# A change to a kernel

A Trainium2 kernel in raw Bass. Each change is traced through the code before it is run; then its result is given, and at the end why.

## The inputs

From the reference program:

~~~python
kernel_name = 'mk_gps_d2_gnn_r16_2d9c27'
~~~

The reference program's inputs, by name, type and shape:

~~~text
x: float32 [625, 1024]
src: int32 [20625]
dst: int32 [20625]
edge_type_8: int32 [20625]
L0_gnn_weight: float32 [8, 1024, 1024]
L0_gnn_root: float32 [1024, 1024]
L0_gnn_bias: float32 [1024]
L0_gnn_w_gate: float32 [2048, 1024]
L0_gnn_b_gate: float32 [1024]
L0_mix_W_qkv: float32 [3072, 1024]
L0_mix_b_qkv: float32 [3072]
L0_mix_W_proj: float32 [1024, 1024]
L0_mix_b_proj: float32 [1024]
L0_mix_proj_mat: float32 [64, 64]
L0_ffn_ln_g: float32 [1024]
L0_ffn_ln_b: float32 [1024]
L0_ffn_w1: float32 [256, 1024]
L0_ffn_w2: float32 [1024, 256]
L1_gnn_W: float32 [1024, 1024]
L1_gnn_b: float32 [1024]
L1_mix_Wq: float32 [1024, 1024]
L1_mix_bq: float32 [1024]
L1_mix_Wk: float32 [1024, 1024]
L1_mix_bk: float32 [1024]
L1_mix_Wv: float32 [1024, 1024]
L1_mix_bv: float32 [1024]
L1_mix_Wo: float32 [1024, 1024]
L1_mix_bo: float32 [1024]
L1_mix_P: float32 [64, 64]
L1_ffn_Wg_s: float32 [128, 1024]
L1_ffn_Wu_s: float32 [128, 1024]
L1_ffn_Wd_s: float32 [1024, 128]
L1_ffn_Wg: float32 [8, 128, 1024]
L1_ffn_Wu: float32 [8, 128, 1024]
L1_ffn_Wd: float32 [8, 1024, 128]
L1_ffn_Wr: float32 [8, 1024]
L1_ffn_rb: float32 [8]
~~~

## The kernel

This version passes the check below. Parts that the changes do not touch are left out, as marked.

~~~python
import itertools
import numpy as np
import concourse.bass as bass
from concourse import mybir
from concourse.alu_op_type import AluOpType as ALU
F32 = mybir.dt.float32
F32R = mybir.dt.float32r
F16 = mybir.dt.float16
BF16 = mybir.dt.bfloat16
I32 = mybir.dt.int32
I16 = mybir.dt.int16
U16 = mybir.dt.uint16
ACT = mybir.ActivationFunctionType
AX = mybir.AxisListType
NODES, D = 625, 1024
P, T = 125, 5
KT = D // 128
# ... lines 18 to 38 left out
NST = 4
NSL = 8
B_PRE0, B_PROJ0, B_PRE1, B_PROJ1, NBIAS = 0, 10, 12, 20, 22
def build(nc, a, out):
    PE, DVE, ALE, POOL, SP = nc.tensor, nc.vector, nc.scalar, nc.gpsimd, nc.sync
    sems = {}
    def S(name):
        if name not in sems:
            sems[name] = nc.alloc_semaphore(name)
        return sems[name]
# ... lines 49 to 54 left out
    def at(name, shape, dt, offset):
        return nc.alloc_sbuf_tensor_at(name, shape, dt, offset=offset)
    R_STREAM = region(NST * 2048 + 2 * NSL * 2048)
    R_XT = region(2 * KT * NP2 * 4)
    R_A = region(50176)
    R_XN = region(2 * T * D * 2)
    R_NAT = region(T * D * 4)
    R_RING = region(T * 2048)
    R_EXTRA = region(20480)
    R_CONST = region(6144)
    R_SMALL = region(2560)
    R_KV = region(1184)
    w_stage = at("w_stage", [128, NST, 512], F32, R_STREAM)
    w_hi = at("w_hi", [128, NSL, 512], F32R, R_STREAM + NST * 2048)
    w_lo = at("w_lo", [128, NSL, 512], F32R, R_STREAM + NST * 2048 + NSL * 2048)
    xt_hi = at("xt_hi", [128, KT, NP2], F32R, R_XT)
    xt_lo = at("xt_lo", [128, KT, NP2], F32R, R_XT + KT * NP2 * 4)
    xn_hi = at("xn_hi", [P, T, D], F16, R_XN)
    xn_lo = at("xn_lo", [P, T, D], F16, R_XN + T * D * 2)
    nat = at("nat", [P, T, D], F32, R_NAT)
    ring = at("ring", [P, T, 512], F32, R_RING)
    ps = nc.alloc_psum_tensor("ps", [128, 8, 512], F32)
    cpl = [R_CONST]
    def const(name, shape, dt):
        o = cpl[0]
        n = int(np.prod(shape[1:])) * mybir.dt.size(dt)
        cpl[0] += n + (-n) % 32
        assert cpl[0] <= R_CONST + 6144
        return at(name, shape, dt, o)
    ident = const("ident", [128, 128], F32)
    ident16 = const("ident16", [128, 128], BF16)
    iota1_16 = const("iota1_16", [128, NP2], F16)
    ones16 = const("ones16", [128, 128], F16)
    ones = const("ones", [128, 128], F32)
    ones_b = const("ones_b", [128, 1], BF16)
    zero = const("zero", [128, 1], F32)
    R_EARLY = cpl[0]
    iota_i = const("iota_i", [128, NP2], I16)
    iota16 = const("iota16", [128, NP2], F16)
    ltri = const("ltri", [128, 128], F32)
    spl = [R_SMALL]
    def small(name, shape, dt):
        o = spl[0]
        n = int(np.prod(shape[1:])) * mybir.dt.size(dt)
        spl[0] += n + (-n) % 32
        assert spl[0] <= R_SMALL + 2560, name
        return at(name, shape, dt, o)
    stats = small("stats", [P, T, 2, 6], F32)
    mv = small("mv", [P, T, 2], F32)
    va = small("va", [P, T], F32)
# ... lines 105 to 111 stand in the diff
    rgam = small("rgam", [128, 2], F32)
    qcur = small("qcur", [128, 1], I32)
    qcand = small("qcand", [128, 1], I32)
    q_rank, q_cand, q_took, q_top, q_part = (
        small(n, [128, 1], F32) for n in ("q_rank", "q_cand", "q_took", "q_top", "q_part"))
    qs = small("qs", [128, 1], F32)
    p_iota = small("p_iota", [128, 1], F32)
    p_iota_i = small("p_iota_i", [128, 1], I32)
    qrs = small("qrs", [128, 1], F32)
    pre = nc.dram_tensor("pre", [G_PRE0, T, P, 512], F32, kind="Internal").ap()
    ao_dram = nc.dram_tensor("ao_dram", [P, T, D], F32, kind="Internal").ap()
    lanes = {"pe": PE, "dve": DVE, "act": ALE}
    phase_no = [0]
    def meet():
        phase_no[0] += 1
        for n, e in lanes.items():
            e.drain().then_inc(S("ph_" + n), 1)
        for n, e in lanes.items():
            for o in lanes:
                if o != n:
                    e.wait_ge(S("ph_" + o), phase_no[0])
    seq = {}
    def nxt(name, by=1):
        seq[name] = seq.get(name, 0) + by
        return seq[name]
    def sig(ins, name):
        ins.then_inc(S(name), 1)
        return (name, nxt(name))
    def dma(dst, src, name, eng=None):
        (eng or ALE).dma_start(dst, src).then_inc(S(name), 16)
        return (name, nxt(name, 16))
    def dma_after(mark, dst, src, name):
        ALE.wait_ge(S(mark[0]), mark[1])
        return dma(dst, src, name)
    def wait(eng, *marks):
        for name, v in marks:
            eng.wait_ge(S(name), v)
    stream = a["stream"]
    def load_chunk(c, q, shift=0):
        SP.wait_ge(S("split_done"), c + 1)
        SP.dma_start(w_stage[:, q % NST, :],
                     stream[bass.ds(c + shift, 1)].rearrange("a p f -> p (a f)")).then_inc(S(f"landed{q % NST}"), 16)
# ... lines 154 to 158 left out
    AHEAD = NST + NSL - 2
    C_REL, C_PROJ, C_GATE, C_L1 = 80, 208, 224, 240
    L1_ORDER = (2, 4, 6, 3, 5, 7, 0, 1)
    def load_x(eng, m):
        eng.dma_start(nat[:, m, :], a["x"][m * P:(m + 1) * P, :]).then_inc(S(f"ld_x{m}"), 16)
# ... lines 164 to 167 left out
    for c in range(NST):
        load_chunk(c, c)
    for c in range(NST, NSL):
        load_chunk(c, c)
    for nm, dst in (("src", ed_src), ("dst", ed_dst), ("typ", ed_typ)):
        SP.dma_start(dst[:], a[nm].rearrange("(p c) -> p c", c=EC)).then_inc(S("ld_edges"), 16)
    SP.wait_ge(S("bd_zero"), 1)
    for i in range(2):
        SP.dma_start(bd[64 * i:64 * i + 64, 64 * i:64 * i + 64], a["pm0"]).then_inc(S("ld_bd"), 16)
    load_rounds(NSL, C_REL)
    for c in range(C_REL, C_REL + AHEAD):
        load_chunk(c, c % NSL, KT * G_PROJ)
    POOL.iota(iota_i[:], pattern=[[1, NP2]], base=0, channel_multiplier=0)
    POOL.iota(p_iota_i[:], pattern=[[0, 1]], base=0, channel_multiplier=1)
    POOL.memset(ident[:], 0.0)
    POOL.memset(ones[:], 1.0)
    POOL.memset(zero[:], 0.0)
    POOL.drain()
    POOL.affine_select(out=ident[:], in_=ident[:], compare_op=ALU.not_equal, fill=1.0, base=0,
                       pattern=[[-1, 128]], channel_multiplier=1)
    POOL.affine_select(out=ltri[:], in_=ones[:], compare_op=ALU.is_gt, fill=0.0, base=0,
                       pattern=[[1, 128]], channel_multiplier=-1)
    POOL.drain().then_inc(S("consts"), 1)
    POOL.sem_inc(S("split_done"), NST)
    POOL.wait_ge(S("ld_x2"), 16)
    for m in (3, 4):
        load_x(POOL, m)
    def split_chunk(c, q, turn):
        POOL.wait_ge(S(f"landed{q % NST}"), 16 * turn)
        POOL.wait_ge(S("w_used"), c + 1)
        POOL.tensor_tensor(w_hi[:, q, :], w_stage[:, q % NST, :], zero[:].to_broadcast([128, 512]),
                           ALU.add).then_inc(S("hi_done"), 1)
        POOL.wait_ge(S("hi_done"), c + 1)
        POOL.tensor_tensor(w_lo[:, q, :], w_stage[:, q % NST, :], w_hi[:, q, :].bitcast(F32),
                           ALU.subtract).then_inc(S("split_done"), 1)
    def split_rounds(first, last):
        with POOL.Fori(first // NSL, last // NSL) as i:
            for q in range(NSL):
                split_chunk(i * NSL + q, q, 2 * i + q // NST + 1)
    C_HAND, C_BACK = 32, 86
    def split_low(c, q):
        POOL.wait_ge(S("hi_done"), c + 1)
        POOL.tensor_tensor(w_lo[:, q, :], w_stage[:, q % NST, :], w_hi[:, q, :].bitcast(F32),
                           ALU.subtract).then_inc(S("split_done"), 1)
    for c in range(NSL):
        split_low(c, c)
    POOL.wait_ge(S("split_done"), NST + C_BACK)
# ... lines 215 to 221 stand in the diff
        split_chunk(c, c % NSL, c // NST + 1)
    def split_act(c):
        ALE.wait_ge(S(f"landed{c % NST}"), 16 * (c // NST + 1))
        ALE.wait_ge(S("w_used"), c + 1)
        ALE.activation(w_hi[:, c % NSL, :], w_stage[:, c % NST, :], ACT.Copy).then_inc(S("hi_done"), 1)
    def split_dve(c):
        DVE.wait_ge(S("hi_done"), c + 1)
        DVE.tensor_tensor(w_lo[:, c % NSL, :], w_stage[:, c % NST, :], w_hi[:, c % NSL, :].bitcast(F32),
                          ALU.subtract).then_inc(S("split_done"), 1)
    PE.sem_inc(S("w_used"), NSL)
    DVE.wait_ge(S("consts"), 1)
    DVE.tensor_copy(iota16[:], iota_i[:])
    DVE.tensor_scalar(iota1_16[:], iota_i[:], 1.0, None, ALU.add)
    DVE.tensor_copy(p_iota[:], p_iota_i[:])
    DVE.tensor_copy(ident16[:], ident[:])
    DVE.memset(ones16[:], 1.0)
    DVE.memset(ones_b[:], 1.0)
    done = {"chunks": 0, "groups": 0}
    DVE.sem_inc(S("bank_free"), T)
    def stats_tile(src, m, halves_=(0, 1)):
        for h in halves_:
            DVE.bn_stats(stats[:, m, h, :], src[:, m, h * 512:(h + 1) * 512])
    def stats_finish():
        DVE.drain()
        for m in range(T):
            DVE.bn_aggr(mv[:, m, :], stats[:, m, :, :])
        DVE.drain()
        DVE.tensor_scalar(va[:], mv[:, :, 1], 1e-5, None, ALU.add)
        mk = sig(DVE.drain(), "dve_step")
        wait(ALE, mk)
        mk = sig(ALE.activation(t5[:], va[:], ACT.Sqrt), "act_step")
        wait(DVE, mk)
        newton_rsqrt()
    def ln_tile(src, dst, m):
        return DVE.tensor_scalar(dst[:, m, :], src[:, m, :], mv[:, m, 0:1], rs[:, m:m + 1], ALU.subtract, ALU.mult)
    def ln_split(src, dst):
        stats_finish()
        low = {}
        def lower(m):
            b = 2 * (m % 4)
            wait(DVE, high[m])
            for j in range(2):
                t_ = DVE.tensor_tensor(xt_lo[:, 4 * j:4 * j + 4, m * P:(m + 1) * P], bank_view(b + j),
                                       xt_hi[:, 4 * j:4 * j + 4, m * P:(m + 1) * P].bitcast(F32), ALU.subtract)
# ... lines 266 to 287 left out
    def newton_rsqrt():
        DVE.reciprocal(rs[:], t5[:])
        DVE.drain()
        DVE.tensor_tensor(t5[:], rs[:], rs[:], ALU.mult)
# ... lines 292 to 296 left out
        DVE.tensor_tensor(rs[:], rs[:], t5[:], ALU.mult)
# ... lines 298 to 301 left out
    def transpose_split(src, width, nk, hi, lo):
        free = []
        for k in range(nk):
# ... lines 305 to 315 left out
            DVE.tensor_tensor(lo[0:width, k, 0:C1], ps[0:width, b, 0:C1],
                              hi[0:width, k, 0:C1].bitcast(F32), ALU.subtract)
            free.append(sig(DVE.tensor_tensor(lo[0:width, k, C1:NODES], ps[0:width, b + 1, 0:C2],
                                              hi[0:width, k, C1:NODES].bitcast(F32), ALU.subtract), "tr_lo"))
# ... lines 320 to 323 left out
    def dense_pe(g, c0, g0, extra_wait=None, between=None):
        for k in range(KT):
            if extra_wait:
                extra_wait(k)
            PE.wait_ge(S("split_done"), NST + c0 + g * KT + k + 1)
# ... lines 329 to 339 left out
    def dense_pe_rows(g, c0, g0):
        for m in range(T):
            PE.wait_ge(S("bank_free"), (g + g0) * T + m + 1)
            for k in range(KT):
                if m == 0:
                    PE.wait_ge(S("split_done"), NST + c0 + g * KT + k + 1)
# ... lines 346 to 356 left out
    def dense_to_pre(groups, bias0, side):
# ... lines 358 to 362 left out
        def load_bias(g):
            ALE.wait_ge(S("bank_free"), (g + g0) * T + T)
            ALE.dma_start(bias_t[:], a["bias"][bass.ds(g + bias0, 1), :].to_broadcast([P, 512])).then_inc(S("b" + tag), 16)
# ... lines 366 to 390 left out
    def first_stats(m):
        DVE.wait_ge(S(f"ld_x{m}"), 16)
        stats_tile(nat, m)
        DVE.drain()
        DVE.bn_aggr(mv[:, m, :], stats[:, m, :, :])
        DVE.drain()
        DVE.tensor_scalar(va[:, m:m + 1], mv[:, m, 1:2], 1e-5, None, ALU.add)
        DVE.drain().then_inc(S("x_var"), 1)
    def newton_row(m):
        r, t, v_ = rs[:, m:m + 1], t5[:, m:m + 1], va[:, m:m + 1]
# ... lines 401 to 406 left out
        DVE.tensor_scalar(t, t, -0.5, 1.5, ALU.mult, ALU.add)
        DVE.drain()
        DVE.tensor_tensor(r, r, t, ALU.mult)
        DVE.drain()
    def first_norm(m):
        DVE.wait_ge(S("x_dev"), m + 1)
        newton_row(m)
        ln_tile(nat, nat, m).then_inc(S("x_norm"), 1)
    def first_low(m):
        DVE.wait_ge(S("x_hi"), m + 1)
        for j in range(2):
            t_ = DVE.tensor_tensor(xt_lo[:, 4 * j:4 * j + 4, m * P:(m + 1) * P], first_view(m, j),
                                   xt_hi[:, 4 * j:4 * j + 4, m * P:(m + 1) * P].bitcast(F32), ALU.subtract)
        t_.then_inc(S("x_low"), 1)
    def first_dev(m):
        ALE.wait_ge(S("x_var"), m + 1)
        ALE.activation(t5[:, m:m + 1], va[:, m:m + 1], ACT.Sqrt).then_inc(S("x_dev"), 1)
    def first_high(m):
        ALE.wait_ge(S("x_turn"), m + 1)
        for j in range(2):
            t_ = ALE.activation(xt_hi[:, 4 * j:4 * j + 4, m * P:(m + 1) * P], first_view(m, j), ACT.Copy)
        t_.then_inc(S("x_hi"), 1)
    def first_turn(m):
        PE.wait_ge(S("x_norm"), m + 1)
        if m >= 2:
            PE.wait_ge(S("x_low"), m - 1)
        for k in range(KT):
            t_ = PE.transpose(ps[:, first_banks(m)[k // 4], (k % 4) * P:(k % 4 + 1) * P], nat[:, m, k * 128:(k + 1) * 128],
                              ident[0:P, 0:P])
        t_.then_inc(S("x_turn"), 1)
    first_stats(0)
    first_norm(0)
    first_stats(1)
    first_norm(1)
    first_low(0)
    first_stats(2)
    first_low(1)
    first_norm(2)
    first_stats(3)
    first_norm(3)
    first_low(2)
    first_stats(4)
# ... lines 449 to 454 stand in the diff
    split_act(0)
    first_high(1)
    split_act(1)
    first_dev(2)
    for c in (2, 3):
        split_act(c)
    first_dev(3)
    first_high(2)
    for c in (4, 5, 6):
        split_act(c)
    first_dev(4)
    first_high(3)
    split_act(7)
    first_high(4)
    first_turn(0)
    first_turn(1)
    PE.wait_ge(S("x_low"), 2)
    for rows in ((0, 1), (2, 3, 4)):
        if rows[0]:
            PE.wait_ge(S("x_low"), T)
        for k in range(KT):
            PE.wait_ge(S("split_done"), NST + k + 1)
            for m in rows:
                if k == 0:
                    PE.wait_ge(S("bank_free"), m + 1)
                last = three(ps[0:P, m, :], xt_hi[:, k, m * P:(m + 1) * P], xt_lo[:, k, m * P:(m + 1) * P],
                             w_hi[:, k, :], w_lo[:, k, :], k == 0, k == KT - 1)
                if m == T - 1:
                    last.then_inc(S("w_used"), 1)
                elif k == KT - 1:
                    last.then_inc(S("bank_full"), 1)
            if rows[0] == 0 and k in (1, 3, 6):
                first_turn(2 + k // 3)
    for m in range(T):
        mk_xn = sig(ALE.activation(xn_hi[:, m, :], nat[:, m, :], ACT.Copy), "act_step")
    def natural16():
        wait(DVE, mk_xn)
        for m in range(T):
            DVE.tensor_tensor(xn_lo[:, m, :], nat[:, m, :], xn_hi[:, m, :], ALU.subtract)
        DVE.drain()
    NB = 626
    adj = at("adj", [P, NBUCKET * NB], I16, R_A)
# ... lines 497 to 526 left out
    assert r_hot + sc_per * 1248 <= R_NAT + T * D * 4
# ... lines 528 to 534 left out
    def split_low_dve(first, last):
        if first == NSL:
            DVE.wait_ge(S("split_done"), NST + NSL)
        for c in range(first, last):
            split_dve(c)
    def bucket_counts(evacuate):
# ... lines 541 to 560 left out
        for b in (0, half):
            DVE.tensor_tensor(key_hot[:, b:b + half], e_key[:].unsqueeze(1).to_broadcast([P, half, EC]),
                              iota16[0:P, b:b + half].unsqueeze(2).to_broadcast([P, half, EC]), ALU.is_equal)
# ... lines 564 to 574 left out
        DVE.tensor_tensor(b_tot[:], scan[:, :, EC - 1], b_beg[:], ALU.subtract)
# ... lines 576 to 580 left out
    def group_buckets(mk):
# ... lines 582 to 592 left out
        DVE.tensor_tensor(b_cum[:], b_cum[:], b_grp[:], ALU.subtract)
# ... lines 594 to 599 left out
        DVE.tensor_tensor(b_off[:], b_off[:], b_beg[:], ALU.subtract)
# ... lines 601 to 605 left out
    def positions(evacuate):
        DVE.tensor_tensor(scan[:], scan[:], b_off[:].unsqueeze(2).to_broadcast([P, NBUCKET, EC]), ALU.add)
# ... lines 608 to 652 left out
    def scatter_act(c, j):
        ALE.wait_ge(S("sc_hot"), c + 1)
        if not row_on_dve(j):
            ALE.activation(sc_row[j][:], sc_lo[j][:], ACT.Copy, scale=e_row1[:, bass.ds(c, 1)])
        ALE.activation(sc_col[j][:], sc_lo[j][:], ACT.Copy, scale=e_col1[:, bass.ds(c, 1)]).then_inc(S("sc_scaled"), 1)
# ... lines 658 to 701 left out
    def beside(dense, evacuate, load_bias, store):
# ... lines 703 to 713 left out
        for g in range(3):
            load_bias(g)
            for c in range((g + 1) * KT, (g + 2) * KT):
                split_act(c)
            store(g)
        load_bias(3)
        for c in range(C_HAND, C_HAND + 4):
            split_act(c)
        wait(ALE, mk)
        mk_zero = sig(ALE.activation(adj[:].bitcast(F32), zero[0:P, :].to_broadcast([P, NBUCKET * NB // 2]), ACT.Copy), "act_step")
# ... lines 724 to 748 left out
        DVE.wait_ge(S("split_done"), NST + C_HAND)
        evacuate(SC0 - 1)
        for c in range(C_HAND + 4, C_HAND + LEAD):
            split_act(c)
            split_dve(c)
        store(SC0 - 1)
        for i in range(SC_GROUPS):
            load_bias(i + SC0)
            for k in range(KT):
                for j in range(sc_per):
                    scatter_act((i * KT + k) * sc_per + j, j)
                    if j == 2:
                        split_act(C_HAND + LEAD + i * KT + k)
# ... lines 762 to 796 left out
        def chunk_at(h, n):
            c = C_HAND + LEAD + (SC_GROUPS + h) * KT + first_of[h].get(n, C_BACK)
            return c if c < C_BACK else None
# ... lines 800 to 802 left out
        for h in range(HI_GROUPS):
            if h < HI_GROUPS - 1:
                load_bias(h + HI0)
            else:
                r = B_PRE0 + G_PRE0 - 1
                ALE.dma_start(last_pre[:], a["bias"][r:r + 1, :].rearrange("(o g) f -> o g f", o=1).to_broadcast(
                    [P, T, 512])).then_inc(S("st_last"), 16)
            for n in range(per):
                if chunk_at(h, n):
                    split_act(chunk_at(h, n))
# ... lines 813 to 847 left out
    ao = at("ao", [P, T, D], F32, R_A)
    z = at("z", [P, T, D], F32, R_A)
    x1 = at("x1", [P, T, D], F32, R_A + T * D * 4)
    w1 = at("w1", [128, KT, FFN0], F32, R_EXTRA)
    w2 = at("w2", [128, FFN0 // 128, D], F32, R_EXTRA + 8192)
    bias_p = at("bias_proj0", [P, 2, 512], F32, R_EXTRA + 16384)
    lng = at("lng", [P, D], F32, R_EXTRA)
    lnb = at("lnb", [P, D], F32, R_EXTRA + D * 4)
    w1q = at("w1q", [128, KT, FFN0], BF16, R_RING)
    w2q = at("w2q", [128, FFN0 // 128, D], BF16, R_RING + 4096)
    gsum = small("gsum", [128, 2], F32)
# ... lines 859 to 875 left out
    for g in range(2):
        SP.dma_start(nat[:, :, g * 512:(g + 1) * 512], pre[g].rearrange("t p f -> p t f")).then_inc(S(f"ld_u{g}"), 16)
    for c in range(C_REL + AHEAD, C_REL + 2 * NSL):
        load_chunk(c, c % NSL, KT * G_PROJ)
    load_rounds(C_REL + 2 * NSL, C_PROJ - NSL, KT * G_PROJ)
    def sp_late(c):
        if c == C_PROJ - 4:
# ... lines 883 to 885 left out
        if C_PROJ - 3 <= c < C_PROJ + 2:
            m = c - (C_PROJ - 3)
            SP.dma_start(x1[:, m, :], a["x"][m * P:(m + 1) * P, :]).then_inc(S("ld_res"), 16)
        if c == C_PROJ + 2:
            SP.wait_ge(S("mt_ready"), 1 + 16 * REL)
            SP.dma_start(w1[:], a["w1t"]).then_inc(S("ld_w"), 16)
        if c == C_PROJ + 3:
            SP.dma_start(w2[:], a["w2t"]).then_inc(S("ld_w"), 16)
        if c == C_PROJ + 4:
            SP.dma_start(bias_p[:], a["bias"][B_PROJ0:B_PROJ0 + 2, :].rearrange("(o g) f -> o g f", o=1).to_broadcast(
                [P, 2, 512])).then_inc(S("ld_bp"), 16)
        if c in (C_PROJ + 12, C_PROJ + 14):
            g = (c - C_PROJ - 12) // 2
            SP.wait_ge(S("feed_full"), KT)
            SP.dma_start(z[:, :, g * 512:(g + 1) * 512], pre[2 + g].rearrange("t p f -> p t f")).then_inc(S("ld_z"), 16)
        if c == C_GATE + 4:
            SP.wait_ge(S("wq_done"), 2)
            SP.dma_start(lng[:], a["ln_g"].to_broadcast([P, D])).then_inc(S("ld_ln"), 16)
            SP.dma_start(lnb[:], a["ln_b"].to_broadcast([P, D])).then_inc(S("ld_ln"), 16)
    for c in range(C_PROJ - NSL, C_L1 + NSL):
        sp_late(c)
        load_chunk(c, c % NSL, KT * G_PROJ if c < C_PROJ else C_REL - C_PROJ if c < C_GATE else
                   L1_ORDER[0] * KT if c >= C_L1 else 0)
# ... lines 909 to 913 left out
    def counts_split(r):
# ... lines 915 to 918 left out
        DVE.tensor_tensor(a_lo[:].rearrange("p t x -> p (t x)"), n, a_hi[:].rearrange("p t x -> p (t x)"),
                          ALU.subtract).then_inc(S("a_ready"), 1)
# ... lines 921 to 939 left out
    def feed_dve(k, n):
        DVE.wait_ge(S("feed_hi"), n + 1)
        DVE.tensor_tensor(xt_lo[:, k, 0:C1], ps[:, 5 + n % 2, 0:C1], xt_hi[:, k, 0:C1].bitcast(F32), ALU.subtract)
        DVE.tensor_tensor(xt_lo[:, k, C1:NODES], ps[:, 7, 128 * (n % 2):128 * (n % 2) + P],
                          xt_hi[:, k, C1:NODES].bitcast(F32), ALU.subtract).then_inc(S("feed_lo"), 1)
# ... lines 945 to 994 left out
    def relation_pe(r, more):
        PE.wait_ge(S("a0_Dd"), r + 1)
        for i in range(2, 18):
# ... lines 998 to 1003 left out
            for t in range(T):
                agg(xn_hi, a_hi, t, t == 0, False)
            with PE.If(many):
                for t in range(T):
                    agg(xn_hi, a_lo, t, False, False)
                    agg(xn_lo, a_lo, t, False, False)
            for t in range(T):
                t_ = agg(xn_lo, a_hi, t, False, t == T - 1)
            t_.then_inc(S("ag_full"), 1)
        def mean_ready(k):
            PE.wait_ge(S("mt_ready"), 1 + r * 16 + 2 * k + 2)
        def beside_first(k, m):
            if m == T - 1 and k in (1, 4, 6):
                {1: att_pe_a, 4: att_pe_b, 6: att_pe_c}[k](r)
        def beside_second(k, m):
            if m == T - 1 and k == 2:
                att_pe_d(r, more)
            if m == T - 1 and k == 3 and not more:
                PE.wait_ge(S("ld_ao"), 16)
                PE.wait_ge(S("a0_Dd"), REL + 1)
            if m == T - 1 and k >= 3 and not more:
                feed_pe(ao, k - 3, k - 3)
        dense_pe(r * 2, c0, g0, mean_ready, beside_first)
        if more:
            PE.wait_ge(S("a0_Ca"), r + 1)
            PE.wait_ge(S("a0_Cd"), r + 1)
            counts_pe(r + 1)
        dense_pe(r * 2 + 1, c0, g0, None, beside_second)
    PE.wait_ge(S("ld_bd"), 32)
    counts_pe(0)
    with PE.Fori(0, REL - 1) as r:
        relation_pe(r, True)
    with PE.Fori(REL - 1, REL) as r:
        relation_pe(r, False)
    def relation_act(r):
        for i in range(2, 18):
            h0, hn = halves[i % 2]
            j = i - 2
            ALE.wait_ge(S("ag_scaled"), r * 16 + j + 1)
            ALE.activation(xt_hi[:, j // 2, h0:h0 + hn], mtmp[j % 4][:, 0:hn], ACT.Copy).then_inc(S("mt_hi"), 1)
        ALE.wait_ge(S("a0_A"), r + 1)
        ALE.activation(qt[:, 1, 0:C1], ps[:, 6, 0:C1], ACT.Copy).then_inc(S("a0_Aa"), 1)
        ALE.wait_ge(S("a0_Bd"), r + 1)
        fview = qkf[:].rearrange("p i t f -> p (i t) f")
# ... lines 1048 to 1053 stand in the diff
        ALE.dma_start(ao_dram[:, :, bass.ds(r * 128, 128)], qkf[:, 0]).then_inc(S("a0_st"), 16)
        ALE.wait_ge(S("a0_st"), r * 16 + 16)
        ALE.wait_ge(S("st_last"), 16 + 16 * T)
        load_head(ALE, r + 1)
    relation_act(REL - 1)
    ALE.wait_ge(S("va_ready"), 1)
# ... lines 1060 to 1065 stand in the diff
            DVE.wait_ge(S("ag_full"), r * 18 + i + 2)
            DVE.tensor_scalar(rcnt[:, h0:h0 + hn], ps[:, bank, 0:hn], 1.0, None, ALU.max).then_inc(S("ag_free"), 1)
        DVE.wait_ge(S("ag_free"), 3 + r * 18 + 2)
        DVE.reciprocal(rcnt[:, 0:NODES], rcnt[:, 0:NODES]).then_inc(S("rcnt"), 1)
    def att_dve_front(r):
        DVE.wait_ge(S("a0_A"), r + 1)
        DVE.tensor_copy(qt[:, 0, 0:C1], ps[:, 5, 0:C1])
        DVE.tensor_copy(qt[:, :, C1:NODES],
                        ps[:, 7, 0:256].rearrange("p (i n) -> p i n", i=2)[:, :, 0:P]).then_inc(S("a0_Ad"), 1)
        DVE.wait_ge(S("a0_B"), r + 1)
        for i in range(2):
            DVE.tensor_reduce(mx[:, i, 0:8], ps[0:P, 5 + i, :].rearrange("p (t f) -> p t f", f=64), AX.X, ALU.max)
        DVE.tensor_reduce(mx[:, :, 8:10], ps[0:P, 7, 0:256].rearrange("p (i t f) -> p i t f", i=2, f=64), AX.X, ALU.max)
        DVE.drain()
        for i in range(2):
            DVE.tensor_tensor(qkf[:, i, 0:4, :].rearrange("p t (s f) -> p (t s) f", s=2),
                              ps[0:P, 5 + i, :].rearrange("p (t f) -> p t f", f=64),
                              mx[:, i, 0:8].unsqueeze(2).to_broadcast([P, 8, 64]), ALU.subtract)
        DVE.tensor_tensor(qkf[:, :, 4, :].rearrange("p i (s f) -> p i s f", s=2),
                          ps[0:P, 7, 0:256].rearrange("p (i s f) -> p i s f", i=2, f=64),
                          mx[:, :, 8:10].unsqueeze(3).to_broadcast([P, 2, 2, 64]), ALU.subtract).then_inc(S("a0_Bd"), 1)
        DVE.wait_ge(S("a0_C"), r + 1)
        DVE.tensor_copy(qft[:, C1:NODES], ps[:, 6, 0:P])
        for s in range(2):
            h = slice(64 * s, 64 * s + 64)
            DVE.tensor_copy(kv[h, 64 * s:64 * s + 64], ps[h, 6, 128 + 64 * s:192 + 64 * s])
            DVE.tensor_copy(kv[h, 128 + s:129 + s], ps[h, 6, 256:257])
        DVE.drain().then_inc(S("a0_Cd"), 1)
    def att_dve_back(r, heads):
        DVE.wait_ge(S("a0_D"), r + 1)
        parts = ((7, 0, 3), (5, 3, 2))
        for bk, m0, n in parts:
            v_ = ps[0:P, bk, 0:130 * n].rearrange("p (t f) -> p t f", f=130)
            DVE.tensor_scalar(den[:, m0:m0 + n, :], v_[:, :, 128:130], 1e-6, None, ALU.add)
        DVE.drain()
        DVE.reciprocal(den[:], den[:])
        DVE.drain()
        for bk, m0, n in parts:
            v_ = ps[0:P, bk, 0:130 * n].rearrange("p (t f) -> p t f", f=130)
            t_ = DVE.tensor_tensor(heads[:, m0:m0 + n, :].rearrange("p t (s f) -> p t s f", s=2),
                                   v_[:, :, 0:128].rearrange("p t (s f) -> p t s f", s=2),
                                   den[:, m0:m0 + n, :].unsqueeze(3).to_broadcast([P, n, 2, 64]), ALU.mult)
        t_.then_inc(S("a0_Dd"), 1)
    def relation_dve(r, more, early=None):
        DVE.wait_ge(S("rcnt"), r + 1)
        def low(j):
            h0, hn = halves[j % 2]
            DVE.wait_ge(S("mt_hi"), r * 16 + j + 1)
            DVE.tensor_tensor(xt_lo[:, j // 2, h0:h0 + hn], mtmp[j % 4][:, 0:hn],
                              xt_hi[:, j // 2, h0:h0 + hn].bitcast(F32), ALU.subtract).then_inc(S("mt_ready"), 1)
# ... lines 1116 to 1138 left out
        for gg in range(2):
            if gg:
                if more:
                    counts_dve(r + 1)
                    att_dve_back(r, qkf[:, 0])
                else:
                    att_dve_back(r, ao[:, :, 7 * 128:8 * 128])
                    for k in range(5):
                        feed_dve(k, k)
            DVE.wait_ge(S(f"ld_u{gg}"), 16)
            for m in range(T):
                wait_bank(DVE, r * 2 + gg, m, c0, g0)
                u_ = nat[:, m, gg * 512:(gg + 1) * 512]
                DVE.wait_ge(S("bank_free"), (r * 2 + g0) * T + T)
                DVE.tensor_tensor(u_, u_, ps[0:P, m, :], ALU.add).then_inc(S("bank_free"), 1)
    def degrees():
        DVE.tensor_reduce(va[:], relation_counts(REL - 1).rearrange("p (t x) -> p t x", x=NB), AX.X, ALU.add)
        DVE.drain()
        DVE.tensor_scalar(va[:], va[:], 1.0, None, ALU.add)
        DVE.drain().then_inc(S("va_ready"), 1)
    counts_dve(0)
    relation_dve(0, True, last_evacuate)
    with DVE.Fori(1, REL - 1) as r:
        relation_dve(r, True)
    relation_dve(REL - 1, False)
    done["chunks"] += REL * 2 * KT
    done["groups"] += REL * 2
    c0, g0 = done["chunks"], done["groups"]
    c1, g1 = c0 + 2 * KT, g0 + 2
    assert (c0, c1) == (C_PROJ, C_GATE)
    def proj_first(k, m):
        if m == T - 1 and k < 3:
            feed_pe(ao, 5 + k, 5 + k)
    def proj_second(k, m):
        if (k, m) == (0, T - 1):
            PE.wait_ge(S("rgam"), 1)
        if m == T - 1:
            feed_pe(nat, k, KT + k)
    dense_pe(0, c0, g0, lambda k: PE.wait_ge(S("feed_lo"), k + 1), proj_first)
    PE.wait_ge(S("gsum"), 1)
    PE.matmul(ps[:, 7, 504:506], ones[:], gsum[:], start=True, stop=True, skip_group_check=True).then_inc(S("gam"), 1)
    dense_pe(1, c0, g0, None, proj_second)
# ... lines 1181 to 1186 stand in the diff
        ALE.activation(wf, wf, ACT.Copy, scale=rgam[:, i:i + 1], bias=MAGIC).then_inc(S("w_round"), 1)
    for k in range(KT):
        kc = slice(k * 128, (k + 1) * 128)
        feed_act(k, KT + k)
        ALE.activation(nat[:, :, kc], nat[:, :, kc], ACT.Tanh).then_inc(S("tanh"), 1)
        if k < 2:
            w, wq = ((w1, w1q), (w2, w2q))[k]
# ... lines 1194 to 1199 stand in the diff
        feed_dve(k, k)
    DVE.wait_ge(S("ld_w"), 32)
# ... lines 1202 to 1220 stand in the diff
            o = x1[:, m, g * 512:(g + 1) * 512]
            DVE.tensor_tensor(o, o, ps[0:P, m, :], ALU.add).then_inc(S("bank_free"), 1)
# ... lines 1223 to 1231 stand in the diff
    DVE.drain()
    DVE.reciprocal(rgam[:], gam[:])
    DVE.drain().then_inc(S("rgam"), 1)
    for k in range(KT):
        feed_dve(k, KT + k)
        if k < 2:
            DVE.wait_ge(S("w_round"), k + 1)
            wf = (w1, w2)[k][:].rearrange("p k f -> p (k f)")
            DVE.tensor_scalar(wf, wf, MAGIC - 1.0, MAGIC + 1.0, ALU.max, ALU.min).then_inc(S("w_clip"), 1)
        if k >= 1:
            less_xn(k - 1)
# ... lines 1243 to 1251 stand in the diff
        DVE.drain()
        DVE.tensor_tensor(x1[:, :, c], x1[:, :, c], z[:, :, c], ALU.add)
        DVE.drain()
    def gate_evac(g, m):
        c = slice(g * 512, g * 512 + 512)
        wait_bank(DVE, g, m, c1, g1)
        DVE.tensor_tensor(z[:, m, c], nat[:, m, c], ps[0:P, m, :], ALU.mult).then_inc(S("bank_free"), 1)
        DVE.wait_ge(S("bank_free"), (g + g1 + 1) * T + m + 1)
        DVE.tensor_tensor(x1[:, m, c], x1[:, m, c], z[:, m, c], ALU.add)
        DVE.drain()
        stats_tile(x1, m, (g,))
    N_SEG, SEG = 8, 128
    habs = at("habs", [P, T, D], F32, R_XN)
    glabs = at("glabs", [P, T, FFN0], F32, R_XN + 10240)
    cand = {w: at(f"cand{w}", [P, T * w // SEG * 8], F32, R_EXTRA + 16384) for w in (D, FFN0)}
    def candidates(source, name, width, m):
        for j in range(2):
            DVE.wait_ge(S(name), 2 * m + j + 1)
            n = width // SEG // 2
            for i in range(j * n, (j + 1) * n):
                o = (m * 2 * n + i) * 8
                DVE.max(cand[width][:, o:o + 8], source[:, m, i * SEG:(i + 1) * SEG])
    def absolute(source, target, name, width, m):
        for j in range(2):
            c = slice(j * width // 2, (j + 1) * width // 2)
            ALE.activation(target[:, m, c], source[:, m, c], ACT.Abs).then_inc(S(name), 1)
    def norm_var(m):
        DVE.drain()
        DVE.bn_aggr(mv[:, m, :], stats[:, m, :, :])
        DVE.drain()
        DVE.tensor_scalar(va[:, m:m + 1], mv[:, m, 1:2], 1.0 + 1e-5, 1e-10, ALU.mult, ALU.add)
        DVE.drain().then_inc(S("h_var"), 1)
    def norm_rows(m):
        r, t, v_ = rs[:, m:m + 1], t5[:, m:m + 1], va[:, m:m + 1]
        DVE.wait_ge(S("h_dev"), m + 1)
        DVE.reciprocal(r, t)
        DVE.drain()
        DVE.tensor_tensor(t, r, r, ALU.mult)
        DVE.drain()
        DVE.tensor_tensor(t, t, v_, ALU.mult)
        DVE.drain()
# ... lines 1293 to 1295 left out
        DVE.scalar_tensor_tensor(nat[:, m, :], x1[:, m, :], mv[:, m, 0:1], lng[:], ALU.subtract, ALU.mult)
        DVE.drain()
        DVE.scalar_tensor_tensor(nat[:, m, :], nat[:, m, :], r, lnb[:], ALU.mult, ALU.add).then_inc(S("h_norm"), 1)
# ... lines 1299 to 1304 left out
    for m in range(T):
        gate_evac(1, m)
        norm_var(m)
        if m >= 1:
            candidates(habs, "h_abs", D, m - 1)
# ... lines 1310 to 1313 left out
        absolute(nat, habs, "h_abs", D, m)
    candidates(habs, "h_abs", D, T - 1)
    for c in range(C_L1, C_L1 + NSL):
        split_act(c)
    done["chunks"] += 4 * KT
    done["groups"] += 4
    q_top8 = small("q_top8", [P, 8], F32)
    q_hot8 = small("q_hot8", [P, 15, 8], F32)
    q_thr = small("q_thr", [P, 15], F32)
    q_cnt15 = small("q_cnt15", [P, 15], F32)
    q_ok15 = small("q_ok15", [128, 15], F32)
    q_steps = small("q_steps", [128, 3], F32)
    q_halves = small("q_halves", [128, 3], F32)
    q_full = small("q_full", [P, 1], F32)
    q_many = small("q_many", [128, 1], I32)
    q_over = small("q_over", [P, 1], F32)
    q_part7 = small("q_part7", [80, 7], F32)
    ROUNDS = 5
    RANKED = (D, FFN0)
    def find_rank(h, width, rank, beside=None):
# ... lines 1334 to 1393 left out
        DVE.tensor_tensor(q_rank[:], q_rank[:], ps[:, 1, 0:1], ALU.subtract)
        DVE.memset(q_cand[:], 0.0)
        for r in range(4):
# ... lines 1397 to 1400 left out
            DVE.tensor_tensor(q_hot8[:], q_top8[:].unsqueeze(1).to_broadcast([P, 15, 8]),
                              q_thr[:].unsqueeze(2).to_broadcast([P, 15, 8]), ALU.is_ge)
# ... lines 1403 to 1423 left out
    def search_all(h, width, rank):
# ... lines 1425 to 1427 left out
        key_hi = at(tag + "_hi", [P, n], I16, R_XN)
        key_lo = at(tag + "_lo", [P, n], U16, R_XN + 10240)
# ... lines 1430 to 1443 left out
        def count_dve(name, i, keys, beside=None):
            for j, n_ in enumerate(pieces):
                c = slice(starts[j] * 128, (starts[j] + n_) * 128)
                DVE.tensor_scalar(mask[:, c], keys[:, c], q_took[0:P, :], q_cand[0:P, :], ALU.subtract,
# ... lines 1448 to 1472 left out
        def search_dve():
# ... lines 1474 to 1482 left out
            DVE.tensor_tensor(q_rank[:], q_rank[:], ps[:, 1, 0:1], ALU.subtract)
# ... lines 1484 to 1506 left out
    def quant_product(h, hq, width, hqt, product):
        nk = width // 128
        back = {}
        def front(m):
# ... lines 1511 to 1514 left out
            wait(PE, sig(ALE.activation(hq[:, m, :], h[:, m, :], ACT.Copy, bias=-MAGIC), "act_step"))
# ... lines 1516 to 1531 left out
    hq = at("hq", [P, T, D], BF16, R_EXTRA)
    hqt = at("hqt", [128, KT, NODES], BF16, R_XN)
    gl = at("gl", [P, T, FFN0], F32, R_NAT)
    glq = at("glq", [P, T, FFN0], BF16, R_EXTRA)
    glt = at("glt", [128, FFN0 // 128, NODES], BF16, R_XN)
    early = iter(range(C_L1, C_L1 + NSL))
# ... lines 1538 to 1540 left out
    find_rank(nat, D, 3201, split_next)
# ... lines 1542 to 1547 left out
    quant_product(nat, hq, D, hqt, up0)
    for m in range(T):
        wait(ALE, up_marks[m])
        ALE.activation(gl[:, m, :], ps[0:P, m, 0:FFN0], ACT.Gelu, scale=qrs[0:P, :]).then_inc(S("gl_done"), 1)
# ... lines 1552 to 1557 left out
    def round_gl(m):
# ... lines 1559 to 1562 left out
        ALE.activation(glq[:, m, :], gl[:, m, :], ACT.Copy, bias=-MAGIC).then_inc(S("gl_done"), 1)
# ... lines 1564 to 1585 left out
    def down_add(m):
        for h in range(2):
            DVE.wait_ge(S("down_full"), 2 * m + h + 1)
            o = x1[:, m, h * 512:(h + 1) * 512]
            DVE.scalar_tensor_tensor(o, ps[0:P, down_bank(m) + h, :], qrs[0:P, :], o, ALU.mult,
                                     ALU.add).then_inc(S("down_free"), 1)
    def down_var(m):
        DVE.drain()
        stats_tile(x1, m)
        DVE.drain()
        DVE.bn_aggr(mv[:, m, :], stats[:, m, :, :])
        DVE.drain()
        DVE.tensor_scalar(va[:, m:m + 1], mv[:, m, 1:2], 1e-5, None, ALU.add)
# ... lines 1599 to 1605 left out
    def again_norm(m):
# ... lines 1607 to 1610 left out
        ln_tile(x1, nat, m).then_inc(S("x_norm"), 1)
# ... lines 1612 to 1616 left out
    def again_low(m):
        DVE.wait_ge(S("x_hi"), T + m + 1)
        for j in range(2):
            t_ = DVE.tensor_tensor(xt_lo[:, 4 * j:4 * j + 4, m * P:(m + 1) * P], again_view(m, j),
                                   xt_hi[:, 4 * j:4 * j + 4, m * P:(m + 1) * P].bitcast(F32), ALU.subtract)
        t_.then_inc(S("x_low"), 1)
    def again_turn(m):
        PE.wait_ge(S("x_norm"), T + m + 1)
        PE.wait_ge(S("x_low") if m >= 2 else S("gl_copied"), T + m - 1 if m >= 2 else T)
        for k in range(KT):
            t_ = PE.transpose(ps[:, again_banks(m)[k // 4], (k % 4) * P:(k % 4 + 1) * P], nat[:, m, k * 128:(k + 1) * 128],
# ... lines 1628 to 1641 left out
    ct_lo = [at(f"ct_lo{k}", [P, NP2], F32R, R_A + 2 * T * D * 4 + k * 2560 if k < 3 else R_EXTRA + 2048 + 12544 + (k - 3) * 2528)
             for k in range(T)]
    c_nat = at("c_nat", [P, T, NODES], F32, R_NAT)
    h_nat = [at(f"h_nat{h}", [P, T, 512], F32, R_XN + h * 10240) for h in range(2)]
    hp_lo = [at(f"hp_lo{h}", [P, T, 512], F32R, R_XN + h * 10240) for h in range(2)]
    hp_hi = [at(f"hp_hi{h}", [P, T, 512], F32R, R_NAT + h * 10240) for h in range(2)]
    ao1 = at("ao1", [P, T, D], F32, R_A)
    bias_l1 = at("bias_l1", [P, 512], F32, R_EXTRA)
    bias_o = at("bias_o", [P, 2, 512], F32, R_NAT + 12544)
    qk_even = at("a1_qk0", [P, 2, T, 128], F32, R_XN)
    qk_odd = at("a1_qk1", [P, 2, T, 128], F32, R_XN + 5120)
# ... lines 1653 to 1655 left out
    vx_even = at("a1_vx0", [P, T, 130], F32, R_XN + 15296)
    vx_late_even = at("a1_vx2", [P, T, 130], F32, R_NAT + 15360)
    qt_early = at("a1_qt0", [128, 2, NODES], F32, R_XN + 10240)
# ... lines 1659 to 1667 left out
    assert c0 == C_L1
# ... lines 1669 to 1694 left out
    for c in range(C_L1 + NSL, C_P1 + 2 * NSL):
# ... lines 1696 to 1699 left out
        load_chunk(c, c % NSL, (L1_ORDER[(c - C_L1) // KT] - (c - C_L1) // KT) * KT if c < C_P1 else 0)
# ... lines 1701 to 1705 left out
    def load_bias1(g):
        ALE.wait_ge(S("bank_free"), (g + g0) * T + T)
        r = B_PRE1 + L1_ORDER[g]
        ALE.dma_start(bias_l1[:], a["bias"][r:r + 1, :].to_broadcast([P, 512])).then_inc(S("ld_bl1"), 16)
# ... lines 1710 to 1735 left out
    ALE.dma_start(bias_o[:], a["bias"][B_PROJ1:B_PROJ1 + 2, :].rearrange("(o g) f -> o g f", o=1).to_broadcast(
# ... lines 1737 to 1814 left out
    for rows in ((0, 1), (2, 3), (4,)):
        PE.wait_ge(S("x_low"), T + rows[-1] + 1)
        PE.wait_ge(S("down_free"), 6 if rows[0] == 0 else 2 * T)
        for k in range(KT):
            PE.wait_ge(S("split_done"), NST + c0 + k + 1)
# ... lines 1820 to 1846 left out
    def att1_act(s):
        if s in A_STEP:
            h = A_STEP.index(s)
            ALE.wait_ge(S("a1_A"), h + 1)
            ALE.activation(qt_of(h)[:, 1, 0:C1], ps[:, 6, 0:C1], ACT.Copy, scale=a1_scale).then_inc(S("a1_Aa"), 1)
# ... lines 1852 to 1859 left out
    def hp_act(h):
        if h == 1:
            ALE.wait_ge(S("a1_C"), HEADS2 - 1)
        for m in range(T):
            ALE.wait_ge(S("bank_free"), (6 + h + g0 + 1) * T + m + 1)
            ALE.activation(hp_hi[h][:, m, :], h_nat[h][:, m, :], ACT.Copy, scale=dis[:, m:m + 1]).then_inc(S("hp_hi"), 1)
# ... lines 1866 to 1887 left out
    def hp_dve(h, m):
        DVE.wait_ge(S("hp_hi"), h * T + m + 1)
        t_ = DVE.scalar_tensor_tensor(hp_lo[h][:, m, :], h_nat[h][:, m, :], dis[:, m:m + 1], hp_hi[h][:, m, :].bitcast(F32),
                                      ALU.mult, ALU.subtract)
        if m == T - 1:
            t_.then_inc(S("hp_ready"), 1)
    def att1_dve(s):
# ... lines 1895 to 1919 left out
        if s in D_STEP:
# ... lines 1921 to 1929 left out
            for bk, m0, n in parts:
                v_ = ps[0:P, bk, 0:130 * n].rearrange("p (t f) -> p t f", f=130)
                t_ = DVE.tensor_tensor(ao1[:, m0:m0 + n, h * 128:(h + 1) * 128].rearrange("p t (s f) -> p t s f", s=2),
                                       v_[:, :, 0:128].rearrange("p t (s f) -> p t s f", s=2),
                                       den[:, m0:m0 + n, :].unsqueeze(3).to_broadcast([P, n, 2, 64]), ALU.mult)
            t_.then_inc(S("a1_Dd"), 1)
    def agg1_dve(n):
# ... lines 1937 to 1941 left out
        o = x1[:, m, h * 512:(h + 1) * 512]
# ... lines 1943 to 1949 left out
    def ct_dve():
        for k in range(T):
# ... lines 1952 to 1956 left out
            for src, c in parts:
                t_ = DVE.tensor_tensor(ct_lo[k][:, c], src, ct_hi[:, k, c].bitcast(F32), ALU.subtract)
            t_.then_inc(S("ct_done"), 1)
        DVE.wait_ge(S("ld_bo"), 16)
        for g in range(2):
            o = x1[:, :, g * 512:(g + 1) * 512]
            DVE.tensor_tensor(o, o, bias_o[:, g, :].unsqueeze(1).to_broadcast([P, T, 512]), ALU.add)
# ... lines 1964 to 1989 left out
    def proj1_evac():
        for g in range(2):
            for m in range(T):
                wait_bank(DVE, g, m, C_P1, G_P1)
                o = x1[:, m, g * 512:(g + 1) * 512]
                DVE.tensor_tensor(o, o, ps[0:P, m, :], ALU.add).then_inc(S("bank_free"), 1)
                DVE.drain()
                stats_tile(x1, m, (g,))
# ... lines 1998 to 2016 left out
    mk = dma(rb[:], a["rb"].to_broadcast([P, NEXP]), "ld_wr")
# ... lines 2018 to 2021 left out
    DVE.tensor_tensor(wr_lo[:], wr[:], wr_hi[:].bitcast(F32), ALU.subtract)
    for n in (xt_hi, xt_lo):
        DVE.tensor_copy(n[:, :, NODES:NP2], zero[:].unsqueeze(1).to_broadcast([128, KT, 1]))
    mk_wr = sig(DVE.drain(), "dve_step")
    meet()
    ln_split(x1, nat)
# ... lines 2028 to 2035 left out
    hid = at("hid", [P, T, (NEXP + 1) * HID], F32, R_XN)
# ... lines 2037 to 2047 left out
    DVE.tensor_tensor(pr[:], ps[0:P, 7, 0:T * NEXP].rearrange("p (t e) -> p t e", t=T),
                      rb[:].unsqueeze(1).to_broadcast([P, T, NEXP]), ALU.add)
# ... lines 2050 to 2053 left out
    pj = pr[:].unsqueeze(2).to_broadcast([P, T, NEXP, NEXP])
    pe_ = pr[:].unsqueeze(3).to_broadcast([P, T, NEXP, NEXP])
# ... lines 2056 to 2058 left out
    DVE.tensor_tensor(eq[:], eq[:], low[:].unsqueeze(1).to_broadcast([P, T, NEXP, NEXP]), ALU.mult)
# ... lines 2060 to 2069 left out
    for g in range(G_UP + 1):
        experts = 2 if g < G_UP else 1
        if g == G_UP:
            for c in range(4):
                PE.wait_ge(S("split_done"), NST + c0 + g * KT + c + 1)
# ... lines 2075 to 2118 left out
    for h in range(2):
        for e in range(NEXP + 1):
            c = c0 + h * (NEXP + 1) + e
            q = c % NSL
            PE.wait_ge(S("split_done"), NST + c + 1)
# ... lines 2124 to 2132 left out
        for m in range(T):
# ... lines 2134 to 2137 left out
            o = x1[:, m, h * 512:(h + 1) * 512]
# ... lines 2139 to 2142 left out
def kernel(**inputs):
# ... lines 2144 to 2150 left out
    ups = np.stack([v["L1_ffn_Wg"], v["L1_ffn_Wu"]], axis=1).reshape(NEXP * 2 * HID, D).T
# ... lines 2152 to 2155 left out
    stream = np.concatenate(
        [chunks(v["L0_gnn_root"]), chunks(gate[D:]), chunks(v["L0_mix_W_qkv"].T), chunks(v["L0_mix_W_proj"].T)]
        + [chunks(v["L0_gnn_weight"][r]) for r in range(REL)]
        + [chunks(gate[:D])]
        + [chunks(v[n].T) for n in ("L1_gnn_W", "L1_mix_Wq", "L1_mix_Wk", "L1_mix_Wv", "L1_mix_Wo")]
        + [chunks(ups), shared, downs])
    bias = np.concatenate([v[n] for n in ("L0_gnn_bias", "L0_gnn_b_gate", "L0_mix_b_qkv", "L0_mix_b_proj", "L1_gnn_b",
                                          "L1_mix_bq", "L1_mix_bk", "L1_mix_bv", "L1_mix_bo")]).reshape(NBIAS, 512)
    arrays = {
        "stream": stream, "bias": bias, "x": v["x"], "src": v["src"], "dst": v["dst"], "typ": v["edge_type_8"],
        "pm0": v["L0_mix_proj_mat"].T, "pm1": v["L1_mix_P"].T, "ln_g": v["L0_ffn_ln_g"][None], "ln_b": v["L0_ffn_ln_b"][None],
        "w1t": v["L0_ffn_w1"].T.reshape(KT, 128, FFN0).transpose(1, 0, 2),
        "w2t": v["L0_ffn_w2"].T.reshape(FFN0 // 128, 128, D).transpose(1, 0, 2),
# ... lines 2169 to 2175 left out
    out = nc.dram_tensor("out_x", [NODES, D], F32, kind="ExternalOutput").ap()
# ... lines 2177 to 2179 left out
~~~

## The check

Each version is built for the chip and then run in the instruction-level simulator with its race detector on. The run must end, and the outputs must be finite and agree with the reference within bounds. A version can fail by a data race, a semaphore race, a deadlock, NaN or inf, wrong values, a read of memory that it has not written, or a refusal by the build. The simulator fills memory that was never written with NaN and refuses most reads of bytes that still belong to an earlier tile.

## Change 1, to the kernel above

~~~diff
--- before.py
+++ after.py
@@ -105,7 +105,7 @@
     rs = small("rs", [P, T], F32)
     t5 = small("t5", [P, T], F32)
     dis = small("dis", [P, T], F32)
-    rs_first = small("rs_first", [P, T], F32)
+    r_first, r_first1, m_first = (small(n, [P, T], F32) for n in ("r_first", "r_first1", "m_first"))
     flag = small("flag", [128, 1], F32)
     flag_i = small("flag_i", [128, 1], I32)
     gam = small("gam", [128, 2], F32)
@@ -215,7 +215,9 @@
     POOL.wait_ge(S("rcnt"), 1)
     for c in range(C_BACK, C_BACK + (-C_BACK) % NSL):
         split_chunk(c, c % NSL, c // NST + 1)
-    split_rounds(C_BACK + (-C_BACK) % NSL, C_L1)
+    split_rounds(C_BACK + (-C_BACK) % NSL, C_PROJ + KT)
+    for c in range(C_PROJ + KT, C_L1):
+        split_low(c, c % NSL)
     POOL.wait_ge(S("split_done"), NST + C_L1 + NSL)
     split_rounds(C_L1 + NSL, nloop * NSL)
     for c in range(nloop * NSL, NSTREAM):
@@ -449,6 +451,9 @@
     first_norm(4)
     first_low(3)
     first_low(4)
+    DVE.tensor_copy(r_first[:], rs[:])
+    DVE.tensor_scalar(r_first1[:], rs[:], 1.0, None, ALU.add)
+    DVE.scalar_tensor_tensor(m_first[:], mv[:, :, 0], -1.0, rs[:], ALU.mult, ALU.mult)
     first_dev(0)
     first_dev(1)
     first_high(0)
@@ -1048,6 +1053,11 @@
         ALE.activation(fview, fview, ACT.Exp, scale=att_scale, bias=eps_t[:]).then_inc(S("a0_E"), 1)
         ALE.wait_ge(S("a0_C"), r + 1)
         ALE.activation(qft[:, 0:C1], ps[:, 5, 0:C1], ACT.Copy).then_inc(S("a0_Ca"), 1)
+    xn32 = at("xn32", [P, T, D], F32, R_XN)
+    def norm_again(m):
+        ALE.activation(xn32[:, m, :], x1[:, m, :], ACT.Identity, scale=r_first[:, m:m + 1], bias=m_first[:, m:m + 1])
+        ALE.activation(x1[:, m, :], x1[:, m, :], ACT.Identity, scale=r_first1[:, m:m + 1],
+                       bias=m_first[:, m:m + 1]).then_inc(S("x_again"), 1)
     with ALE.Fori(0, REL - 1) as r:
         relation_act(r)
         ALE.wait_ge(S("a0_Dd"), r + 2)
@@ -1060,6 +1070,12 @@
     mk_deg = sig(ALE.activation(t5[:], va[:], ACT.Sqrt), "act_step")
     for k in range(KT):
         feed_act(k, k)
+        if k == 4:
+            ALE.wait_ge(S("ld_res"), 16 * T)
+            norm_again(0)
+            norm_again(1)
+    for m in (2, 3, 4):
+        norm_again(m)
     def counts_dve(r):
         for i in range(2):
             bank, h0, hn = ag_bank(i)
@@ -1181,6 +1197,8 @@
     dense_pe(0, c1, g1, lambda k: PE.wait_ge(S("feed_lo"), KT + k + 1))
     dense_pe_rows(1, c1, g1)
     MAGIC = 1.5 * 2.0 ** 23
+    for c in range(C_PROJ + KT, C_GATE):
+        split_act(c)
     ALE.wait_ge(S("rgam"), 1)
     for i, w in enumerate((w1, w2)):
         wf = w[:].rearrange("p k f -> p (k f)")
@@ -1194,6 +1212,9 @@
             ALE.wait_ge(S("w_clip"), k + 1)
             ALE.activation(wq[:].rearrange("p k f -> p (k f)"), w[:].rearrange("p k f -> p (k f)"), ACT.Copy,
                            bias=-MAGIC).then_inc(S("wq_done"), 1)
+        split_act(C_PROJ + 2 * KT + k)
+    for c in range(C_GATE + KT, C_L1):
+        split_act(c)
     newton_after(mk_deg)
     DVE.tensor_copy(dis[:], rs[:])
     for k in range(5, KT):
@@ -1202,19 +1223,12 @@
     for i, w in enumerate((w1, w2)):
         DVE.tensor_reduce(gsum[:, i:i + 1], w[:].rearrange("p k f -> p (k f)"), AX.X, ALU.add, apply_absolute_value=True)
     DVE.drain().then_inc(S("gsum"), 1)
-    DVE.wait_ge(S("ld_res"), 16 * T)
     DVE.wait_ge(S("ld_bp"), 16)
-    for g in range(2):
-        o = x1[:, :, g * 512:(g + 1) * 512]
-        DVE.tensor_tensor(o, o, bias_p[:, g, :].unsqueeze(1).to_broadcast([P, T, 512]), ALU.add)
+    for m in range(T):
+        DVE.wait_ge(S("x_again"), m + 1)
+        o = x1[:, m, :]
+        DVE.tensor_tensor(o, o, bias_p[:].rearrange("p g f -> p (g f)"), ALU.add)
     DVE.drain()
-    def add_xn(m):
-        DVE.tensor_tensor(x1[:, m, :], x1[:, m, :], xn_hi[:, m, :], ALU.add)
-        DVE.drain()
-        DVE.tensor_tensor(x1[:, m, :], x1[:, m, :], xn_lo[:, m, :], ALU.add)
-        DVE.drain()
-    add_xn(0)
-    add_xn(1)
     def proj_evac(g):
         for m in range(T):
             wait_bank(DVE, g, m, c0, g0)
@@ -1223,9 +1237,7 @@
     def less_xn(k):
         kc = slice(k * 128, (k + 1) * 128)
         DVE.wait_ge(S("tanh"), k + 1)
-        DVE.tensor_tensor(nat[:, :, kc], nat[:, :, kc], xn_hi[:, :, kc], ALU.subtract)
-        DVE.drain()
-        DVE.tensor_tensor(nat[:, :, kc], nat[:, :, kc], xn_lo[:, :, kc], ALU.subtract)
+        DVE.tensor_tensor(nat[:, :, kc], nat[:, :, kc], xn32[:, :, kc], ALU.subtract)
     proj_evac(0)
     DVE.wait_ge(S("gam"), 1)
     DVE.tensor_scalar(gam[:], ps[:, 7, 504:506], 1.0 / (FFN0 * D), 1e-5, ALU.mult, ALU.add)
@@ -1243,9 +1255,6 @@
     proj_evac(1)
     less_xn(KT - 1)
     DVE.drain()
-    add_xn(2)
-    add_xn(3)
-    add_xn(4)
     def gate_front(g):
         c = slice(g * 512, g * 512 + 512)
         DVE.tensor_tensor(z[:, :, c], z[:, :, c], nat[:, :, c], ALU.mult)
~~~

### Trace

1. The diff, in order.
   - Smalls: `rs_first` becomes `r_first, r_first1, m_first`, each [P, 5] F32.
   - POOL: `split_rounds` now ends at `C_PROJ + KT` = 216. `split_low` then covers chunks 216..239 on `hi_done` and `split_done`.
   - DVE: three ops after `first_low(4)` fill the new smalls from `rs` and `mv`.
   - ACT: `xn32` is placed at R_XN, and `norm_again(m)` reads and writes x1 and increments `x_again`.
   - ACT: `norm_again` calls are added in and after the first feed loop, behind `ld_res` ≥ 80.
   - ACT: `split_act(216..223)` comes before the `rgam` wait, 224..231 go inside the k loop, and 232..239 follow it.
   - DVE: the x1 bias add is per m on `x_again`. `add_xn` and the DVE `ld_res` wait are removed, and `less_xn` uses `xn32`.

2. Small tiles. Each takes 20 bytes, padded to 32, so R_SMALL grows by 64 bytes. No total is formed here.

3. New DVE ops. Does `rs[:]` hold all five rows when copied? `first_norm(4)` runs `newton_row(4)`, which ends with `DVE.tensor_tensor(r, r, t, ALU.mult)` and `DVE.drain()`. Each `mv` row was followed by a drain in `first_stats`. The in0 is [P, 5] at stride 2, the in1 is [P, 5], and the scalar is immediate. The values are r, r+1 and -mean·r. The later `newton_after(mk_deg)` overwrites `rs` and `t5`, not the new smalls, and the ACT readers come whole relations later, past `a0_Dd` waits whose increments lie behind DVE drains.

4. `xn32` over `xn_hi`/`xn_lo`. The size is T·D·4 = 20480 bytes, exactly `region(2 * T * D * 2)`. Can ACT overwrite them while PE still reads them in `agg`? ACT writes after `feed_act(4, 4)`. The matching `feed_pe(ao, 4, 4)` is issued at k = 7 of the last relation's second dense group, after every `agg`. The Trainium skill's TensorE page says matmuls complete in program order, so a feed signalled full implies the aggregation finished. The wait inside `feed_act` is left out; `feed_full` is named elsewhere. The printed DVE readers of the halves in this phase, `add_xn` and `less_xn`, are both gone or converted.

5. x1 ordering. `ALE.wait_ge(S("ld_res"), 16 * T)` needs all five loads, issued by SP at c = 205..209. The last follows `load_chunk(208)`, which needs `split_done` ≥ 209, that is 205 chunks split. Chunk 204 needs `w_used` ≥ 205; less the initial 8, that is 197 chunks used, long before ACT stands there. In `norm_again` the first activation only reads x1 and the second writes it in place with the increment. DVE waits `x_again` ≥ m+1 before adding the bias. The math is x·(r+1) - mean·r, equal to x + xn. `bias_p` as "p (g f)" is [P, 1024] and matches. `less_xn` reads `xn32` after DVE has seen `x_again` = 5.

6. Does moving high splits to ACT deadlock?
   - `split_act(223)` needs `w_used` ≥ 224, so 216 chunks used (0..215). That is projection group 0, all split by POOL, whose feeds 5..7 ACT has already served. PE's later `gsum` wait depends on DVE after `feed_dve(7)`, not on these splits.
   - `rgam` follows `proj_evac(0)`. DVE reaches that after `x_again` = 5, which ACT gives before `split_act(216)`.
   - In the loop, `split_act(224 + k)` needs `w_used` ≥ 225 + k, so chunk 216 + k used, at step k of group 1. k = 0 needs 216 and k = 7 needs 223.
   - SP waits for `wq_done` ≥ 2 only before loading chunk 228. ACT gets there having needed only 225.
   - `split_act(239)` needs chunk 231 used, the end of gate group 0, which needs DVE's `proj_evac(1)`, free of ACT by then. No cycle appears.

7. Who increments `hi_done` around the handover at 216? POOL does, in `split_chunk`: `POOL.tensor_tensor(w_hi...).then_inc(S("hi_done"), 1)` then `POOL.wait_ge(S("hi_done"), c + 1)`. That wait is meant to certify POOL's own high half. From 216 on ACT also increments it: `ALE.activation(w_hi...).then_inc(S("hi_done"), 1)`. Is ACT's increment for 216 ordered after POOL's waits for 213, 214 and 215?
   - First ACT wait: `landed0` ≥ 16·(54+1) = 880. Chunk 216 is loaded after `SP.wait_ge(S("split_done"), 217)`. Less NST = 4, that is 213 chunks, indices 0..212.
   - Second ACT wait: `w_used` ≥ 217. Less the initial 8, that is 209 used, indices 0..208.
   - Earlier feed: `feed_act(7, 7)` depends on `feed_pe(ao, 7, 7)` at k = 2, m = 4 of projection group 0. There PE has waited `split_done` ≥ 4 + 208 + 3 = 215, so 211 chunks, indices 0..210.
   - `ld_res` gives only about 205 chunks.
   The strongest of these covers index 212. The highs of 213, 214 and 215 and the waits for 214, 215 and 216 stay concurrent with ACT's increment.

8. Concrete bad order: `hi_done` stands at 213 while POOL's high op of chunk 213 is running. ACT finishes chunk 216's high and lifts it to 214. `POOL.wait_ge(S("hi_done"), 214)` then passes on ACT's increment, with `w_hi[:, 5, :]` possibly unfinished. The wait is now one that two unordered increments can meet.

9. Is there a guard elsewhere? The other handovers have one. `POOL.wait_ge(S("split_done"), NST + C_BACK)` precedes POOL's return, and DVE waits `NST + NSL` before taking over low halves. The old ACT takeover at C_L1 stood after `absolute(..., T - 1)`, behind the last gate evacuation, which implies chunk 239 was consumed. The new takeover at 216 has neither. ACT's waits between `norm_again(4)` and `split_act(216)` are none.

10. The low side: POOL remains the sole incrementer of `split_done` through 239, so that semaphore is clean. The next takeover at C_L1 is by ACT for highs after its own 239, in order on one queue.

11. Weighing. Values, memory reuse and progress all trace clean. The one fault is `hi_done` at the POOL to ACT handover. In actual time POOL likely finishes 215 first, since ACT spends six wide activations before it, so numbers would probably be right. A detector judging by ordering should report the `hi_done` wait around 214..216. The forecast is a semaphore race.

Verdict before the run: it fails with a semaphore race (chance of passing: 14 in 100).

### Result

The version failed with a semaphore race.

~~~text
SemaphoreRace: Activation (I-12101) increments semaphore 114:hi_done from 216 to 217 and is not ordered after Pool (I-315)'s wait for it >= 214, which can be met by Pool (I-313) (incremented it to 214) and also by this update: on hardware the wait may pass after either.
~~~

## Trying a fix

Step 7 found this fault: Activation's `hi_done` increment from 216 to 217 is chunk 216's high half, while Pool's wait for 214, met by its own increment to 214, belongs to chunk 213. The takeover needs a wait that lies behind Pool's chunk 215.

~~~diff
--- before.py
+++ after.py
@@ -1198,4 +1198,5 @@
     dense_pe_rows(1, c1, g1)
     MAGIC = 1.5 * 2.0 ** 23
+    ALE.wait_ge(S("split_done"), NST + C_PROJ + KT)
     for c in range(C_PROJ + KT, C_GATE):
         split_act(c)
~~~

`split_done` at 220 means that Pool finished the low half of chunk 215, behind its `hi_done` waits for 214, 215 and 216. Pool's increment to 221 needs chunk 216's high from ACT, so the new wait cannot be met late. Chunks up to 215 need only 0..207 consumed, and ACT has served all `ao` feeds, so no cycle appears. A later fault in the normalised rows or the gate could still have been hidden. Chance of passing: 85 in 100.

The patched version passed the check.

The run confirms that the handover is now ordered and that the kept lines give agreeing outputs; the patched version was not run on a chip. The patch cures the fault: every Pool `hi_done` wait for chunks 213, 214 and 215 comes before the `split_done` increments that ACT now awaits. It gives up the overlap of ACT's high half of chunk 216 with Pool's splits of chunks 213 to 215. No hidden second fault appeared.

## Why change 1 failed

The rule that decides the case: an increment that a >= wait did not count is safe when it is ordered after that wait, or after the increments that the wait counted. ACT's first new increment had neither order. Before the change Pool alone raised `hi_done` from chunk 86 through chunk 239, and its own queue kept the order.

Harm on a chip is unclear (not run). An early pass lets Pool's low half start before its high half completes. Both cover the same 128 partitions from start 0, so each core reads what it wrote itself. The Trainium skill's GPSIMD page describes a stale read of partitions that a different core wrote in the preceding Pool instruction, which is not the case here.

The trace in hindsight. The forecast was right, and by the real cause. Step 7 decided it: its bound of chunks 0..212 makes the wait for 214 the first exposed one. Recounted, 880, 209, 215 and 211 also hold. Step 11's guess that Pool would in fact finish first fits ACT's increment, which started from 216. Step 8's bad order remains not run, and whether it would spoil data stays open. Step 2 formed no total, and step 4 left the wait inside `feed_act` unseen. The failing version built and ran as far as this race; clean values and progress beyond it are shown by the patched version, which keeps those lines.

To carry over. When a later stretch of a chunk stream moves its counter increments to another engine, compute the last chunk whose increment of that counter the new engine's existing waits prove done, and compare it with the last chunk for which the old engine waits on its own increment of that counter; here 212 against 215.
